# A change to a kernel

A Trainium2 kernel in Tile. Each change is traced through the code before it is run; then its result is given, and at the end why.

## The inputs

The reference program's inputs, by name, type and shape:

~~~text
x: float32 [8192, 32]
src: int32 [262144]
dst: int32 [262144]
edge_attr_32: float32 [262144, 32]
edge_attr_4: float32 [262144, 4]
edge_type_64: int32 [262144]
edge_weight: float32 [262144]
L0_gnn_weight: float32 [64, 32, 32]
L3_gnn_W1: float32 [32, 64]
L3_gnn_b1: float32 [64]
L3_gnn_W2: float32 [64, 256]
L3_gnn_b2: float32 [256]
L3_gnn_si_w0: float32 [8, 8]
L3_gnn_si_w1: float32 [8, 8]
~~~

## The kernel

This version passes the check below. Parts that the changes do not touch are left out, as marked.

~~~python
from contextlib import ExitStack
import numpy as np
import concourse.bacc as bacc
import concourse.bass as bass
import concourse.tile as tile
from concourse import mybir
from concourse._compat import with_exitstack
from concourse.bass_utils import run_bass_kernel_spmd
from concourse.masks import make_identity
FP = mybir.dt.float32
BF = mybir.dt.bfloat16
I32 = mybir.dt.int32
AF = mybir.ActivationFunctionType
OP = mybir.AluOpType
AX = mybir.AxisListType
PSUM = bass.MemoryType.PSUM
DRAM = bass.MemoryType.DRAM
P = 128
N = 8192
E = 262144
D = 32
R = 64
NB = N // P
# ... lines 24 to 27 left out
TT = E // P
GT = 8
GG = TT // GT
WS = N // GG
WT = 32
LC = 8
NC = E // P
TG = 4
# ... lines 36 to 38 left out
NG = NSLOT // GE
SG = 8
NSG = NG // SG
ST = SG * TG
NT = NSLOT // P
W = 40
BC = 16
CH = 64
CC = 512
NCC = P * D // CC
class Flow:
    def __init__(self, tc, engine, name):
        self.e, self.n, self.seen = engine, 0, {}
        self.sem = tc.alloc_semaphore(f"{name}_done")
    def after(self, *marks):
        for sem, n in filter(None, marks):
            if self.seen.get(id(sem), 0) < n:
                self.e.wait_ge(sem, n)
                self.seen[id(sem)] = n
        return self.e
    def mark(self, ins):
        ins.then_inc(self.sem, 1)
        self.n += 1
        self.seen_self = self.n
        return (self.sem, self.n)
class Landing:
    def __init__(self, tc, name):
        self.sem, self.n = tc.alloc_semaphore(name), 0
    def add(self, ins):
        ins.then_inc(self.sem, 16)
        self.n += 16
# ... lines 70 to 75 stand in the diff
    dram = ctx.enter_context(tc.tile_pool(name="fdram", bufs=1, space=DRAM))
    const = ctx.enter_context(tc.tile_pool(name="fconst", bufs=1))
# ... lines 78 to 123 stand in the diff
                v = v.rearrange("p (a b c) -> p a b c", b=shape[1], c=shape[2])
            elif len(shape) == 4:
                v = v.rearrange("p (a b c d) -> p a b c d", b=shape[1], c=shape[2], d=shape[3])
# ... lines 127 to 179 stand in the diff
                    c = (2 * k + h) * 512
# ... lines 181 to 234 stand in the diff
            lo, hi = 0, LC
            while 4 * (d0 + lo) + j < 0:
                lo += 1
            while 4 * (d0 + hi - 1) + j >= GG:
                hi -= 1
# ... lines 240 to 336 stand in the diff
    hs = cut(3, 512)
    si_s, sis = cut(P), cut(P)
    z = cut(NB, D)
    zx = cut(2, P)
    ef = cut(3, 2, 512)
    sh = cut(3, WT, 4)
    a0 = cut(2, WT, 16)
    vs = cut(WT, 8, 3)
    a1 = cut(WT, 8)
    vm = cut(2, WT, 3, 8)
    MW = 344
    NP, NO = 5, 5
    p = cut(NP, 4, MW)
    pr = cut(2, 4, 64)
    red = cut(2, 4, 8)
    oh = cut(NO, 4, P)
    r1 = cut(24)
    S.after(*free)
    V.after(*free)
    c_ld = Landing(tc, "ld_c")
    for q in range(4):
        c_ld.add(S.e.dma_start(w1_s[q * D:(q + 1) * D, :], w1))
    c_ld.add(S.e.dma_start(b1_s[0:64], b1))
    c_ld.add(S.e.dma_start(w2_s[0:65], w2))
    zm = V.mark(V.e.memset(si_s, 0.0))
    for k in range(3):
        hm = V.mark(V.e.memset(hs[64:65, k], 1.0))
    S.after(zm)
    for q in range(4):
        c_in = c_ld.add(S.e.dma_start(si_s[q * D:(q + 1) * D, q * D:(q + 1) * D], si))
    e_ld = [Landing(tc, f"ld_ef{k}") for k in range(3)]
# ... lines 368 to 374 stand in the diff
        S.after(ef_free[k], sh_free[k])
        e_in = e_ld[k].add(S.e.dma_start(ef[:, k], a["ea32"][:, 2 * s:2 * s + 2, :]))
        s_in = s_ld[k].add(S.e.dma_start(sh[:, k].rearrange("p t c -> p (t c)"),
# ... lines 378 to 384 stand in the diff
        u = s % 2
        V.after(b["s"])
        sm = V.mark(V.e.tensor_scalar(shv, shv, ALPHA, None, op0=OP.mult))
        V.after(landed, sm)
        xv = xg[:, k]
        v = xv[:, :, 8:].rearrange("p t (i m) -> p t i m", m=3)
        vmk = V.mark(V.e.tensor_tensor(vs, v, shv[:, :, None, 1:4].to_broadcast([P, WT, 8, 3]), op=OP.mult))
        V.e.tensor_tensor(a0[:, u, :, 0:8], xv[:, :, 0:8], shv[:, :, 0:1].to_broadcast([P, WT, 8]), op=OP.mult)
        V.e.tensor_tensor(vm[:, u].rearrange("p t m i -> p t i m"), v,
                          shv[:, :, None, 0:1].to_broadcast([P, WT, 8, 3]), op=OP.mult)
        V.after(vmk)
        rm = V.mark(V.e.tensor_reduce(a1, vs, AX.X, OP.add))
        V.after(rm)
        b["f"] = V.mark(V.e.tensor_scalar(a0[:, u, :, 8:16], a1, float(C110), None, op0=OP.mult))
    V.after(c_in)
    V.after(V.mark(V.e.tensor_scalar(sis, si_s, float(SI), None, op0=OP.mult)))
# ... lines 401 to 407 stand in the diff
    for j in range(NB // 4):
        xv = x_b[:, 4 * j:4 * j + 4, :].rearrange("p d f -> p (d f)")
        u = j % 2
        PE.after(zf[u])
        tm = PE.mark(PE.e.transpose(bank[:, 3 + u, 0:P], xv, ident))
        A.after(tm)
        am = A.mark(A.e.activation(zx[:, u], bank[:, 3 + u, 0:P], AF.Copy))
        PE.after(am, sv)
        pm = PE.mark(PE.e.matmul(bank[:, 5 + u, 0:P], zx[:, u], sis, start=True, stop=True))
        V.after(pm)
        zf[u] = zm = V.mark(V.e.tensor_add(z[:, 4 * j:4 * j + 4, :].rearrange("p d f -> p (d f)"),
                                           bank[:, 5 + u, 0:P], xv))
    PE.after(*zf)
    A.after(c_in, hm)
    h_free = zm
    w_free = [zm, zm]
    agg_free = [zm, zm]
    quad = {}
    w_mark = {}
    nxt = [0]
    done = 0
# ... lines 429 to 432 left out
    def hidden(q):
# ... lines 434 to 436 left out
        pm = PE.mark(PE.e.matmul(bank[0:64, 2, :], w1_s[r * D:(r + 1) * D, :],
# ... lines 438 to 445 left out
    for q in range(NQ + 4):
        if q + 1 < NQ:
            hidden(q + 1)
        if q < NQ:
            k, wp = w_bank()
            PE.after(quad[q]["h"], w_free[k])
            for t in range(4):
                ins = PE.e.matmul(wp[:, t, :], hs[0:65, q % 3, t * P:(t + 1) * P], w2_s[0:65], start=True, stop=True)
# ... lines 454 to 456 left out
        if 0 <= c < NQ:
            g = c // 2
            PE.after(quad[c + 2]["v"], agg_free[g % 2] if c % 2 == 0 else None)
            for t in range(4):
                ins = PE.e.matmul(bank[:, g % 2, 0:MW], oh[:, c % NO, t, :], p[:, c % NP, t, :],
                                  start=(c % 2 == 0 and t == 0), stop=(c % 2 == 1 and t == 3))
            quad[c]["a"] = PE.mark(ins)
        prev = (V.sem, V.n)
# ... lines 465 to 471 left out
        ins = None
        if 0 <= q - 2 < NQ:
            c = q - 2
            ins = V.e.tensor_tensor(p[:, c % NP, :, 320:344].rearrange("p t (o m) -> p t o m", m=3),
# ... lines 476 to 478 left out
        if 0 <= q - 1 < NQ:
            ins = V.e.tensor_reduce(red[:, (q - 1) % 2], pr[:, (q - 1) % 2].rearrange("p t (o i) -> p t o i", i=8),
                                    AX.X, OP.add)
        if q < NQ:
# ... lines 483 to 497 left out
            ins = one_hot(oh[:, q % NO], 4 * q, 4)
        if ins is not None:
# ... lines 500 to 504 left out
                if q % 8 == 7:
                    taken[batch[s]["xg"]] = d
            if 0 <= q - 2 < NQ and (q - 2) % 8 == 7:
                s = (q - 2) // 8
                sh_free[s % 3] = d
                if s + 3 < NS:
                    fetch(s + 3)
        c = q - 3
        if 0 <= c < NQ and c % 2 == 1:
            g = c // 2
            V.after(quad[c]["a"])
            V.e.tensor_reduce(win[:, g, 0:8], bank[:, g % 2, 0:128].rearrange("p (o k) -> p o k", k=16), AX.X, OP.add)
            rm = V.mark(V.e.tensor_reduce(r1, bank[:, g % 2, 128:320].rearrange("p (mo i) -> p mo i", i=8), AX.X, OP.add))
            V.after(rm)
            gm = V.mark(V.e.tensor_tensor(win[:, g, 8:].rearrange("p (o m) -> p o m", m=3),
                                          bank[:, g % 2, 320:344].rearrange("p (o m) -> p o m", m=3),
                                          r1.rearrange("p (m o) -> p o m", o=8), op=OP.add))
# ... lines 522 to 528 stand in the diff
    nc = tc.nc
    V, A, G, T = nc.vector, nc.scalar, nc.gpsimd, nc.tensor
    dram = ctx.enter_context(tc.tile_pool(name="dram", bufs=1, space=DRAM))
    const = ctx.enter_context(tc.tile_pool(name="const", bufs=1))
    recs = dram.tile([NSLOT, W], FP, name="recs")
    ytab = dram.tile([N * R, D], FP, name="ytab")
    xtabs = [dram.tile([N, D], FP, name=f"xtab{i}") for i in range(3)]
    parts = [dram.tile([NG, P, D], FP, name=f"parts{i}") for i in range(4)]
    ident = const.tile([P, P], FP, name="ident")
    make_identity(nc, ident)
    iota_n = const.tile([P, P], FP, name="iota_n")
    G.iota(iota_n, pattern=[[1, P]], base=0, channel_multiplier=0, allow_small_or_imprecise_dtypes=True)
    iota_p = const.tile([P, 1], FP, name="iota_p")
    G.iota(iota_p, pattern=[[0, 1]], base=0, channel_multiplier=1, allow_small_or_imprecise_dtypes=True)
    eps = const.tile([P, 1], FP, name="eps")
    V.memset(eps, EPS)
    ones_f = const.tile([P, P], FP, name="ones_f")
    V.memset(ones_f, 1.0)
    gsel = const.tile([P, 5, NB], FP, name="gsel")
    with ExitStack() as ph:
        big = ph.enter_context(tc.tile_pool(name="big", bufs=1))
        wk = ph.enter_context(tc.tile_pool(name="wk", bufs=2))
        rp = ph.enter_context(tc.tile_pool(name="rp", bufs=3))
        ps = ph.enter_context(tc.tile_pool(name="ps", bufs=1, space=PSUM))
# ... lines 553 to 561 left out
        V.tensor_scalar(bk_i, dst_i, 7, None, op0=OP.arith_shift_right)
        bk = big.tile([P, NC], BF, name="bk")
        V.tensor_copy(bk, bk_i)
        lo_i = big.tile([P, NC], I32, name="lo_i")
        V.tensor_scalar(lo_i, dst_i, 127, None, op0=OP.bitwise_and)
# ... lines 567 to 570 left out
        upper = big.tile([P, P], FP, name="upper")
        V.tensor_scalar(upper, iota_n, iota_p, None, op0=OP.is_gt)
# ... lines 573 to 585 left out
        T.matmul(nb_ps, cnt, ones_f, start=True, stop=True)
# ... lines 587 to 596 left out
        G.iota(gid, pattern=[[P, 5]], base=0, channel_multiplier=1, allow_small_or_imprecise_dtypes=True)
# ... lines 598 to 609 left out
        half = big.tile([P, NB, 2], FP, name="half")
        G.iota(half, pattern=[[2, NB], [0, 2]], base=0, channel_multiplier=0, allow_small_or_imprecise_dtypes=True)
        par_i = big.tile([P, 1], I32, name="par_i")
        G.iota(par_i, pattern=[[0, 1]], base=0, channel_multiplier=1)
        par_j = big.tile([P, 1], I32, name="par_j")
        V.tensor_scalar(par_j, par_i, 1, None, op0=OP.bitwise_and)
# ... lines 616 to 622 left out
        T.matmul(pre_ps, m2, pn, start=True, stop=True)
        pre = big.tile([P, 2], FP, name="pre")
# ... lines 625 to 635 left out
        V.tensor_scalar(s_(4), s_(3), float(GE), s_(2), op0=OP.mult, op1=OP.add)
# ... lines 637 to 640 left out
        G.iota(jv, pattern=[[1, half_ge]], base=0, channel_multiplier=0, allow_small_or_imprecise_dtypes=True)
        V.tensor_scalar(s_(7), par, float(half_ge), None, op0=OP.mult)
        jw = big.tile([P, half_ge], FP, name="jw")
        V.tensor_scalar(jw, jv, s_(7), None, op0=OP.add)
        used = big.tile([P, half_ge], FP, name="used")
        V.tensor_scalar(used, jw, s_(1), s_(6), op0=OP.is_lt, op1=OP.mult)
        ppos = big.tile([P, half_ge], I32, name="ppos")
        V.scalar_tensor_tensor(ppos, jw, s_(5), used, op0=OP.add, op1=OP.add)
# ... lines 649 to 657 left out
        G.iota(iota_b, pattern=[[1, NB], [0, BC]], base=0, channel_multiplier=0, allow_small_or_imprecise_dtypes=True)
        before = big.tile([P, BC, BC], BF, name="before")
        V.tensor_tensor(before, iota_n[:, :BC, None].to_broadcast([P, BC, BC]),
                        iota_n[:, None, :BC].to_broadcast([P, BC, BC]), op=OP.is_gt)
        w0_s = big.tile([D, R * D], FP, name="w0_s")
# ... lines 663 to 668 left out
            xT = wk.tile([D, P], FP, name="xT")
            A.activation(xT, tp, AF.Copy)
            yp = ps.tile([P, R * D], FP, name="py")
            for k in range(4):
                T.matmul(yp[:, k * 512:(k + 1) * 512], xT, w0_s[:, k * 512:(k + 1) * 512], start=True, stop=True)
            ys = wk.tile([P, R * D], FP, name="ys")
# ... lines 675 to 677 left out
        V.tensor_scalar(run, gstart, float(GE), None, op0=OP.mult)
# ... lines 679 to 686 left out
            rec = rp.tile([P, CH, W], FP, name="rec")
# ... lines 688 to 705 left out
                oh = wk.tile([P, NB, BC], BF, name="oh")
# ... lines 707 to 710 left out
                pp = ps.tile([P, 2, NB], FP, name="pp", bufs=2)
                T.matmul(pp[:, 0], upper_b, s, start=True, stop=True)
                T.matmul(pp[:, 1], ones_b, s, start=True, stop=True)
                base = wk.tile([P, NB], FP, name="base")
# ... lines 715 to 729 left out
    keep = ctx.enter_context(tc.tile_pool(name="keep", bufs=1))
# ... lines 731 to 736 left out
        G.indirect_dma_start(out=dest, out_offset=None, in_=table,
                             in_offset=bass.IndirectOffsetOnAxis(ap=idx, axis=0))
    def layer(l, table, x_in, x_out):
        with ExitStack() as ph:
            sb = ph.enter_context(tc.tile_pool(name=f"sb{l}", bufs=2))
            pst = ph.enter_context(tc.tile_pool(name=f"ps{l}", bufs=1, space=PSUM))
# ... lines 743 to 764 left out
                idx = sb.tile([P, ST], I32, name="idx", bufs=3)
                V.tensor_copy(idx, meta[:, ts, 1 if l == 0 else 0])
                xg = sb.tile([P, ST, D], FP, name="xg", bufs=3)
# ... lines 768 to 770 left out
                    msg = sb.tile([P, ST, D], FP, name="msg")
# ... lines 772 to 778 left out
                    oh = sb.tile([P, TG, P], FP, name="oh", bufs=4)
# ... lines 780 to 787 left out
        with ExitStack() as ph:
            sb = ph.enter_context(tc.tile_pool(name=f"ln{l}", bufs=2))
            pst = ph.enter_context(tc.tile_pool(name=f"lnps{l}", bufs=2, space=PSUM))
# ... lines 791 to 804 left out
                acc = pst.tile([NB, CC], FP, name="acc")
# ... lines 806 to 824 left out
                yc = sb.tile([NB, nn, D], FP, name="yc")
                V.tensor_sub(yc, y, st[:, 1, :, None].to_broadcast([NB, nn, D]))
                sq = sb.tile([NB, nn, D], FP, name="sq")
# ... lines 828 to 836 left out
    def edge_products(sb, pst, g, rc, xg, w1_s, b1_s, w2_s, hts):
# ... lines 838 to 847 left out
        vm = sb.tile([P, ST, 3, 8], FP, name="vm")
        V.tensor_tensor(vm.rearrange("p t m i -> p t (m i)").rearrange("p t (m i) -> p t i m", i=8), v,
                        sh[:, :, None, 0:1].to_broadcast([P, ST, 8, 3]), op=OP.mult)
        msg = sb.tile([P, ST, D], FP, name="msg")
# ... lines 852 to 892 left out
def gnn_kernel(ctx: ExitStack, tc, x, src, dst, ea32, ea4, et, ew, w0, w1, b1, w2, si, laid, out):
    nc = tc.nc
    keep = ctx.enter_context(tc.tile_pool(name="result", bufs=1))
    res, bad = in_order(tc, x, laid, w0, w1, b1, w2, si, keep)
    n_bad = nc.values_load(bad[0:1, 0:1], min_val=0, max_val=P)
    with tc.If(n_bad == 0) as fits:
        nc.sync.dma_start(out.rearrange("(d p) f -> p d f", p=P), res)
    with fits.Else():
        any_order(tc, x, src, dst, ea32, ea4, et, ew, w0, w1, b1, w2, si, out)
def kernel(**inputs):
    g = {k: np.asarray(v) for k, v in inputs.items()}
    w0 = g["L0_gnn_weight"].transpose(1, 0, 2).reshape(D, R * D)
    w2 = np.concatenate([g["L3_gnn_W2"], g["L3_gnn_b2"][None]]).reshape(65, 4, 8, 8)
    w2 = np.concatenate([
        w2[:, [0, 3]].transpose(0, 3, 1, 2).reshape(65, 128),
        w2[:, 1].transpose(0, 2, 1).reshape(65, 64),
        w2[:, 2].transpose(0, 2, 1).reshape(65, 64)], axis=1)
    si = np.zeros((D, D), g["L3_gnn_si_w0"].dtype)
    si[:8, :8] = g["L3_gnn_si_w0"]
    for m in range(3):
        si[8 + m::3, 8 + m::3] = g["L3_gnn_si_w1"]
    arrays = {
        "x": g["x"], "src": g["src"], "dst": g["dst"], "ea32": g["edge_attr_32"], "ea4": g["edge_attr_4"],
# ... lines 916 to 922 stand in the diff
    laid = {f"laid_{k}": np.ascontiguousarray(v) for k, v in laid.items()}
    nc = bacc.Bacc("TRN2", target_bir_lowering=False, num_devices=1)
    args = [nc.dram_tensor(k, v.shape, mybir.dt.from_np(v.dtype), kind="ExternalInput").ap()
            for k, v in arrays.items()]
    more = {k[5:]: nc.dram_tensor(k, v.shape, mybir.dt.from_np(v.dtype), kind="ExternalInput").ap()
            for k, v in laid.items()}
    out = nc.dram_tensor("out_x", (N, D), FP, kind="ExternalOutput").ap()
    with tile.TileContext(nc) as tc:
        gnn_kernel(tc, *args, more, out)
    r = run_bass_kernel_spmd(nc, [arrays | laid], core_ids=[0])
    return r.results[0]["out_x"]
~~~

## The check

Each version is built for the chip and then run in the instruction-level simulator with its race detector on. The run must end, and the outputs must be finite and agree with the reference within bounds. A version can fail by a data race, a semaphore race, a deadlock, NaN or inf, wrong values, a read of memory that it has not written, or a refusal by the build. The simulator fills memory that was never written with NaN and refuses most reads of bytes that still belong to an earlier tile. Tile gives a tile its slot at its first write; tiles of one tag take their slots in the order in which the code first writes them, while other ready work may be reordered; a deadlock over slots is found when the kernel is built.

## Change 1, to the kernel above

~~~diff
--- before.py
+++ after.py
@@ -70,6 +70,11 @@
         return (self.sem, self.n)
     def mark(self):
         return (self.sem, self.n)
+MS = 64
+RG = 4
+NU = N // 8
+CB = 256
+AW = 41200
 @with_exitstack
 def in_order(ctx: ExitStack, tc, x, a, w0, w1, b1, w2, si, keep):
     nc = tc.nc
@@ -78,46 +83,51 @@
     pool = ctx.enter_context(tc.tile_pool(name="fps", bufs=1, space=PSUM))
     m = {}
     m["ytab"] = dram.tile([N * R, D], FP, name="fytab")
-    m["xtabs"] = [dram.tile([N, D], FP, name=f"fxtab{i}") for i in range(3)]
+    m["xtab"] = dram.tile([N, D], FP, name="fxtab")
+    m["hist"] = dram.tile([8, GG + 4, 16], FP, name="fhist")
+    m["amat"] = dram.tile([P, NU * 512], FP, name="famat")
+    m["cmat"] = dram.tile([P, NU * 512], BF, name="fcmat")
     def sb(name, shape, dt=FP):
         m[name] = const.tile(shape, dt, name="f_" + name)
-    for name in ("x_a", "x_b"):
-        sb(name, [P, NB, D])
-    for name, dt in (("src", I32), ("row", I32), ("rel", FP), ("ew", FP)):
+    sb("x_b", [P, NB, D])
+    for name, dt in (("src", I32), ("row", I32), ("rel", FP)):
         sb(name, [P, TT], dt)
     sb("ident", [P, P])
     sb("shift", [P, 10 * WS])
     sb("iota_s", [P, P])
-    sb("eps", [P, 1])
-    sb("ones", [P, 1])
-    sb("ok", [P, 4])
-    sb("win", [P, GG, D])
-    sb("xg", [P, 4, WT, D])
+    sb("stack", [P, D])
+    sb("upper", [P, P])
+    sb("small", [P, 8])
     sb("lnf", [P, 3, LC * D])
     sb("lns", [P, 4, LC])
-    sb("arena", [P, 24 * 1024 - 512])
+    sb("arena", [P, AW])
     m["bank"] = pool.tile([P, 8, 512], FP, name="bank")
-    res = keep.tile([P, NB, D], FP, name="res")
+    res = keep.tile([P, NB, D], FP, name="x_a")
+    m["x_a"] = res
     bad = keep.tile([1, 1], I32, name="bad")
     with tc.tile_critical():
-        raw_layers(tc, x, a, w0, w1, b1, w2, si, m, res, bad)
+        raw_layers(tc, x, a, w0, w1, b1, w2, si, m, bad)
     return res, bad
-def raw_layers(tc, x, a, w0, w1, b1, w2, si, m, res, bad):
+def raw_layers(tc, x, a, w0, w1, b1, w2, si, m, bad):
     nc = tc.nc
     PE, V, A, G, S = (Flow(tc, e, n) for e, n in ((nc.tensor, "pe"), (nc.vector, "dve"), (nc.scalar, "act"),
                                                   (nc.gpsimd, "pool"), (nc.sync, "sp")))
     bank, arena = m["bank"], m["arena"]
-    x_a, x_b, src, row, rel, ew = (m[k] for k in ("x_a", "x_b", "src", "row", "rel", "ew"))
-    ident, shift, eps, ok, win, xg = (m[k] for k in ("ident", "shift", "eps", "ok", "win", "xg"))
-    ytab, xtabs = m["ytab"], m["xtabs"]
+    x_a, x_b, src, row, rel = (m[k] for k in ("x_a", "x_b", "src", "row", "rel"))
+    ident, shift, stack, small = (m[k] for k in ("ident", "shift", "stack", "small"))
+    iota_s = m["iota_s"]
+    ytab, xtab, hist, amat, cmat = (m[k] for k in ("ytab", "xtab", "hist", "amat", "cmat"))
     class Carve:
-        def __init__(self):
-            self.at = 0
-        def __call__(self, *shape, parts=P):
+        def __init__(self, at=0):
+            self.at = at
+        def __call__(self, *shape, dt=FP, parts=P):
             n = int(np.prod(shape))
-            v = arena[:parts, self.at:self.at + n]
-            self.at += n
-            assert self.at <= arena.shape[1], self.at
+            words = n if dt != BF else n // 2
+            v = arena[:parts, self.at:self.at + words]
+            if dt != FP:
+                v = v.bitcast(dt)
+            self.at += words
+            assert self.at <= AW, self.at
             if len(shape) == 2:
                 v = v.rearrange("p (a b) -> p a b", b=shape[1])
             elif len(shape) == 3:
@@ -127,53 +137,105 @@
             return v
     def load(q, sem, dest, source):
         return Landing(tc, sem).add(q.e.dma_start(dest, source))
+    def now(f):
+        return (f.sem, f.n)
+    def own(f, ins):
+        mk = f.mark(ins)
+        f.after(mk)
+        return mk
+    cut = Carve()
+    meta_l = cut(P, 32, dt=BF)
+    meta_k = cut(P, 32, dt=BF)
+    meta_w = cut(P, 32)
+    oh_l = cut(2, 16, P)
+    oh_k = cut(2, 16, 2, 64)
+    st_a = cut(2, 4, 2, 256)
+    st_c = cut(2, 4, 2, 256, dt=BF)
+    xg = cut(4, WT, D)
+    oh = cut(2, 16, P)
+    win = cut(GG, D)
+    end0 = cut.at
+    cut = Carve(8192)
+    rg = cut(64, MS, 3)
+    rgi = rg.rearrange("p a b c -> p (a b c)").bitcast(I32).rearrange("p (a b c) -> p a b c", b=MS, c=3)
+    oh_hi = Carve(8192)(512, 8, dt=BF)
+    oh_lo = Carve(8192 + 2048)(512, 16, dt=BF)
+    c8 = Carve(8192 + 2048 + 4096)(GG, 16, parts=8)
+    dg = Carve(8192 + 2048 + 4096 + 4096)
+    dg4, pre, idx, idx2 = dg(4, 64), dg(2, 64), dg(64, dt=I32), dg(64, dt=I32)
+    cut = Carve(8192 + 12288)
+    ys = cut(6, R * D)
+    xT = cut(NB // 4, P)
+    w0_s = cut(R * D)
+    digits = x_b.rearrange("p d f -> p (d f)")
+    hi_b = digits[:, 0:TT // 2].bitcast(BF)
+    lo_b = digits[:, TT // 2:TT].bitcast(BF)
+    tmp = Carve(end0)
+    iota = bank[:, 7, 0:P]
+    w_ps = bank[:, 7, P:P + 384]
     x_in = load(S, "ld_x", x_a, x.rearrange("(d p) f -> p d f", p=P))
-    cut = Carve()
-    w0_s = cut(R * D)
-    xT = cut(NB // 4, P)
-    ys = cut(2, 4, R * D)
-    tmp = [m["xg"].rearrange("p k t f -> p (k t f)")[:, k * TT:(k + 1) * TT].bitcast(I32) for k in range(2)]
-    base = m["win"].rearrange("p g f -> p (g f)")[:, 0:TT].rearrange("p (g t) -> p g t", t=GT)
     w_ld = Landing(tc, "ld_w0")
     for q in range(4):
         w_in = w_ld.add(A.e.dma_start(w0_s[q * D:(q + 1) * D, :], w0))
-    et_in = load(S, "ld_et", tmp[0], a["et"])
+    dsti = rel.bitcast(I32)
+    dst_in = load(S, "ld_dst", dsti, a["dst"])
+    row_in = load(S, "ld_et", row, a["et"])
     src_in = load(A, "ld_src", src, a["src"])
-    dst_in = load(S, "ld_dst", tmp[1], a["dst"])
-    ew_in = load(A, "ld_ew", ew, a["ew"])
-    iota = bank[:, 7, 0:P]
-    ids = m["shift"][:, 96:96 + P]
+    nxt = Carve(8192)(TT, dt=I32)
+    nxt_in = load(A, "ld_nxt", nxt, a["nxt"])
+    ids = shift[:, 96:96 + P]
     z0 = V.mark(V.e.memset(shift, 0.0))
-    g0 = G.mark(G.e.iota(m["iota_s"], pattern=[[1, P]], base=0, channel_multiplier=0,
+    g0 = G.mark(G.e.iota(iota_s, pattern=[[1, P]], base=0, channel_multiplier=0,
                          allow_small_or_imprecise_dtypes=True))
-    G.mark(G.e.memset(ident, 0.0))
-    G.after((G.sem, G.n))
+    own(G, G.e.memset(ident, 0.0))
     g1 = G.mark(G.e.affine_select(out=ident, in_=ident, compare_op=OP.not_equal, fill=1.0, base=0,
                                   pattern=[[-1, P]], channel_multiplier=1))
-    g2 = G.mark(G.e.iota(base, pattern=[[WS, GG], [0, GT]], base=-WS, channel_multiplier=0,
-                         allow_small_or_imprecise_dtypes=True))
+    base = Carve(8192 + 2048)(GG, GT, dt=I32)
+    g2 = G.mark(G.e.iota(base, pattern=[[WS, GG], [0, GT]], base=-WS, channel_multiplier=0))
+    upper = m["upper"]
+    own(G, G.e.memset(upper, 1.0))
+    g3 = G.mark(G.e.affine_select(out=upper, in_=upper, compare_op=OP.is_gt, fill=0.0, base=0,
+                                  pattern=[[1, P]], channel_multiplier=-1))
+    eps, ok = small[:, 0:1], small[:, 2:6]
     V.e.memset(eps, EPS)
-    V.e.memset(m["ones"], 1.0)
+    V.e.memset(small[:, 1:2], 1.0)
     V.after(g0)
-    V.e.tensor_copy(iota, m["iota_s"])
+    V.e.tensor_copy(iota, iota_s)
     V.after(g1, z0)
-    v_id = V.mark(V.e.tensor_copy(ids, ident))
+    V.e.tensor_copy(ids, ident)
+    for q in range(4):
+        V.e.tensor_copy(stack[q * D:(q + 1) * D, :], ident[q * D:(q + 1) * D, q * D:(q + 1) * D])
+    v_id = V.mark(V.e.memset(small[:, 6:8], 0.0))
     PE.after(x_in, g1)
     half = {}
     for j in range(NB // 4):
-        b = 6 + j % 2 if j % 2 == 0 else 5
+        b = 5 + j % 2
         PE.after(half.get(b))
         tm = PE.mark(PE.e.transpose(bank[:, b, 0:P], x_a[:, 4 * j:4 * j + 4, :].rearrange("p d f -> p (d f)"), ident))
         V.after(tm)
         half[b] = V.mark(V.e.tensor_copy(xT[:, j, :], bank[:, b, 0:P]))
-    xt_done = half[5]
-    y_ld = [[Landing(tc, f"st_y{k}{q}") for q in range(4)] for k in range(2)]
+    V.after(src_in, row_in)
+    r0 = own(V, V.e.scalar_tensor_tensor(row, src, float(R), row, op0=OP.mult, op1=OP.add))
+    V.after(dst_in, nxt_in, g2)
+    own(V, V.e.tensor_tensor(nxt, dsti, nxt, op=OP.is_gt))
+    V.e.tensor_reduce(ok[:, 2:3], nxt, AX.X, OP.max)
+    own(V, V.e.tensor_tensor(dsti, dsti, base.rearrange("p g t -> p (g t)"), op=OP.subtract))
+    own(V, V.e.tensor_scalar(nxt, dsti, 4, None, op0=OP.arith_shift_right))
+    own(V, V.e.tensor_scalar(base.rearrange("p g t -> p (g t)"), dsti, 15, None, op0=OP.bitwise_and))
+    V.e.tensor_copy(hi_b, nxt)
+    V.e.tensor_copy(lo_b, base.rearrange("p g t -> p (g t)"))
+    own(V, V.e.tensor_copy(rel, dsti))
+    V.e.tensor_reduce(ok[:, 0:1], rel, AX.X, OP.max)
+    own(V, V.e.tensor_reduce(ok[:, 1:2], rel, AX.X, OP.min))
+    y_ld = [Landing(tc, f"st_y{k}") for k in range(6)]
     PE.after(w_in, half[6], half[5])
     freed = [None] * 3
     n = 0
     for j in range(NB // 4):
-        for k in range(2):
-            for q in range(4):
+        for q in range(4):
+            u = (4 * j + q) % 6
+            ld = y_ld[u]
+            for k in range(2):
                 yp = bank[:, 2 * (n % 3):2 * (n % 3) + 2, :]
                 PE.after(freed[n % 3])
                 for h in range(2):
@@ -181,54 +243,62 @@
                     ins = PE.e.matmul(yp[:, h], xT[q * D:(q + 1) * D, j, :], w0_s[q * D:(q + 1) * D, c:c + 512],
                                       start=True, stop=True)
                 pm = PE.mark(ins)
-                o = ys[:, j % 2, q, k * 1024:(k + 1) * 1024]
-                yf = yp.rearrange("p h c -> p (h c)")
-                ld = y_ld[j % 2][q]
-                if q % 2:
-                    V.after(pm, ld.mark() if j > 1 else None)
-                    done = V.mark(V.e.tensor_copy(o, yf))
-                else:
-                    A.after(pm, ld.mark() if j > 1 else None)
-                    done = A.mark(A.e.activation(o, yf, AF.Copy))
+                Q = V if q % 2 else A
+                Q.after(pm, ld.mark() if ld.n else None)
+                o, yf = ys[:, u, k * 1024:(k + 1) * 1024], yp.rearrange("p h c -> p (h c)")
+                done = Q.mark(Q.e.tensor_copy(o, yf) if q % 2 else Q.e.activation(o, yf, AF.Copy))
                 freed[n % 3] = done
                 n += 1
-                if k == 1:
-                    d = 4 * j + q
-                    Q = S if q % 2 else A
-                    Q.after(done)
-                    ld.add(Q.e.dma_start(ytab[d * P * R:(d + 1) * P * R, :].rearrange("(p r) f -> p (r f)", p=P),
-                                         ys[:, j % 2, q, :]))
-    y_done = [ld.mark() for lds in y_ld for ld in lds]
-    V.after(src_in, et_in, dst_in, g2)
-    r0 = V.mark(V.e.scalar_tensor_tensor(row, src, float(R), tmp[0], op0=OP.mult, op1=OP.add))
-    V.after(V.mark(V.e.tensor_copy(rel, tmp[1])))
-    V.after(V.mark(V.e.tensor_sub(rel, rel, base.rearrange("p g t -> p (g t)"))))
-    V.e.tensor_reduce(ok[:, 0:1], rel, AX.X, OP.max)
-    V.after(V.mark(V.e.tensor_reduce(ok[:, 1:2], rel, AX.X, OP.min)))
-    V.after(V.mark(V.e.tensor_scalar(ok[:, 2:3], ok[:, 0:1], float(P - 1), None, op0=OP.is_gt)))
-    om = V.mark(V.e.tensor_scalar(ok[:, 3:4], ok[:, 1:2], 0.0, ok[:, 2:3], op0=OP.is_lt, op1=OP.max))
-    PE.after(om, *freed)
-    pm = PE.mark(PE.e.matmul(bank[0:1, 0, 0:1], ok[:, 3:4], m["ones"], start=True, stop=True))
-    V.after(pm)
-    setup = V.mark(V.e.tensor_copy(bad, bank[0:1, 0, 0:1]))
-    A.after(setup)
+            d = 4 * j + q
+            Q = S if q % 2 else A
+            Q.after(done)
+            ld.add(Q.e.dma_start(ytab[d * P * R:(d + 1) * P * R, :].rearrange("(p r) f -> p (r f)", p=P), ys[:, u, :]))
+    y_done = [ld.mark() for ld in y_ld]
     g_ld = [Landing(tc, f"gath{k}") for k in range(4)]
     state = {"n": 0}
     taken = [None] * 4
-    def gathers(table, idx, s):
+    def indirect(dest, table, ix):
+        return G.e.indirect_dma_start(out=dest, out_offset=None, in_=table,
+                                      in_offset=bass.IndirectOffsetOnAxis(ap=ix, axis=0))
+    def gathers(table, ix, s):
         k = state["n"] % 4
         state["n"] += 1
         G.after(taken[k])
         for t in range(WT):
-            G.e.indirect_dma_start(out=xg[:, k, t, :], out_offset=None, in_=table[:, :],
-                                   in_offset=bass.IndirectOffsetOnAxis(ap=idx[:, s * WT + t:s * WT + t + 1], axis=0)
-                                   ).then_inc(g_ld[k].sem, 16)
+            indirect(xg[:, k, t, :], table[:, :], ix[:, s * WT + t:s * WT + t + 1]).then_inc(g_ld[k].sem, 16)
         g_ld[k].n += 16 * WT
         return k, g_ld[k].mark()
     lnf, lns = m["lnf"], m["lns"]
-    x_st = [Landing(tc, f"st_x{l}") for l in range(3)]
+    x_st = Landing(tc, "st_x")
     ln_last = [None]
-    def normalize(l, c, acc, acc_free, wins, x_in, x_out):
+    def normalize(l, c, acc, pm, x_in, x_out, x3=None):
+        ds = slice(c * LC, (c + 1) * LC)
+        y, yc, sq = (lnf[:, k].rearrange("p (d f) -> p d f", f=D) for k in range(3))
+        V.after(pm, ln_last[0])
+        read = own(V, V.e.tensor_add(y, acc.rearrange("p (d f) -> p d f", f=D), x_in[:, ds, :]))
+        own(V, V.e.tensor_reduce(lns[:, 0], y, AX.X, OP.add))
+        own(V, V.e.tensor_scalar(lns[:, 1], lns[:, 0], 1.0 / D, None, op0=OP.mult))
+        vm = V.mark(V.e.tensor_sub(yc, y, lns[:, 1, :, None].to_broadcast([P, LC, D])))
+        A.after(vm)
+        V.after(A.mark(A.e.activation(sq, yc, AF.Square)))
+        A.after(V.mark(V.e.tensor_reduce(lns[:, 2], sq, AX.X, OP.add)))
+        V.after(A.mark(A.e.activation(lns[:, 0], lns[:, 2], AF.Sqrt, bias=eps, scale=1.0 / D)))
+        own(V, V.e.reciprocal(lns[:, 3], lns[:, 0]))
+        xo = x_out[:, ds, :]
+        ln_last[0] = V.mark(V.e.tensor_tensor(xo, yc, lns[:, 3, :, None].to_broadcast([P, LC, D]), op=OP.mult))
+        if x3 is not None:
+            r1, r2 = y, sq
+            V.after(ln_last[0])
+            own(V, V.e.tensor_copy(x3[:, ds, 0:D], xo))
+            own(V, V.e.tensor_sub(r1, xo, x3[:, ds, 0:D]))
+            own(V, V.e.tensor_copy(x3[:, ds, D:2 * D], r1))
+            own(V, V.e.tensor_sub(r2, r1, x3[:, ds, D:2 * D]))
+            ln_last[0] = V.mark(V.e.tensor_copy(x3[:, ds, 2 * D:], r2))
+        if l == 2:
+            S.after(ln_last[0])
+            x_st.add(S.e.dma_start(xtab.rearrange("(d p) f -> p d f", p=P)[:, ds, :], xo))
+        return read
+    def windows(c, acc, free):
         d0 = c * LC
         todo = []
         for j in [0, 1, 2, 3, -2, -1, 4]:
@@ -240,97 +310,290 @@
             if lo < hi:
                 todo.append((j, lo, hi))
         wv = win.rearrange("p (d j) f -> p d j f", j=4)
-        PE.after(acc_free, wins)
+        PE.after(*free)
         for n, (j, lo, hi) in enumerate(todo):
             g0 = 4 * (d0 + lo) + j
             ins = PE.e.matmul(acc[:, lo * D:hi * D].rearrange("p (d f) -> p d f", f=D),
                               shift[:, P - WS * j:2 * P - WS * j], wv[:, g0 // 4:g0 // 4 + hi - lo, g0 % 4, :],
                               start=(n == 0), stop=(n == len(todo) - 1))
-        pm = PE.mark(ins)
-        ds = slice(d0, d0 + LC)
-        y, yc, sq = (lnf[:, k].rearrange("p (d f) -> p d f", f=D) for k in range(3))
-        V.after(pm, ln_last[0])
-        read = V.mark(V.e.tensor_add(y, acc.rearrange("p (d f) -> p d f", f=D), x_in[:, ds, :]))
-        V.after(read)
-        V.after(V.mark(V.e.tensor_reduce(lns[:, 0], y, AX.X, OP.add)))
-        V.after(V.mark(V.e.tensor_scalar(lns[:, 1], lns[:, 0], 1.0 / D, None, op0=OP.mult)))
-        vm = V.mark(V.e.tensor_sub(yc, y, lns[:, 1, :, None].to_broadcast([P, LC, D])))
-        A.after(vm)
-        am = A.mark(A.e.activation(sq, yc, AF.Square))
-        V.after(am)
-        vm = V.mark(V.e.tensor_reduce(lns[:, 2], sq, AX.X, OP.add))
-        A.after(vm)
-        am = A.mark(A.e.activation(lns[:, 0], lns[:, 2], AF.Sqrt, bias=eps, scale=1.0 / D))
-        V.after(am)
-        V.after(V.mark(V.e.reciprocal(lns[:, 3], lns[:, 0])))
-        ln_last[0] = V.mark(V.e.tensor_tensor(x_out[:, ds, :], yc, lns[:, 3, :, None].to_broadcast([P, LC, D]),
-                                              op=OP.mult))
-        if l < 3:
-            S.after(ln_last[0])
-            x_st[l].add(S.e.dma_start(xtabs[l].rearrange("(d p) f -> p d f", p=P)[:, ds, :], x_out[:, ds, :]))
-        return read
+        return PE.mark(ins)
     def ready(c):
         return min(GG, 4 * (LC * (c + 1) - 1) + 5)
-    NS = TT // WT
-    cut = Carve()
-    oh = cut(2, WT, P)
-    msg = cut(2, WT, D)
-    oh_free = [None, None]
-    agg_free = [setup, setup]
-    acc_free = [setup, setup]
-    last_acc = 0
     def one_hot(o, t, n):
         return V.e.tensor_tensor(o, iota[:, None, :].to_broadcast([P, n, P]),
                                  rel[:, t:t + n, None].to_broadcast([P, n, P]), op=OP.is_equal)
-    for l, (table, x_in, x_out) in enumerate(((ytab, x_a, x_b), (xtabs[0], x_b, x_a), (xtabs[1], x_a, x_b))):
-        if l == 0:
-            G.after(setup, *y_done)
-            V.after(*y_done)
-        else:
-            G.after(x_st[l - 1].mark())
-        if l == 1:
-            V.after(ew_in)
-        done = 0
-        per = 512 // D
-        for s in range(NS):
-            k, landed = gathers(table, row if l == 0 else src, s)
-            o = s % 2
-            V.after(oh_free[o])
-            for t in range(0, WT, 16):
-                om = one_hot(oh[:, o, t:t + 16], s * WT + t, 16)
-            om = V.mark(om)
-            mv = xg[:, k]
-            if l == 1:
-                V.after(landed)
-                mv = msg[:, o]
-                taken[k] = om = V.mark(V.e.tensor_tensor(
-                    mv, xg[:, k], ew[:, s * WT:(s + 1) * WT, None].to_broadcast([P, WT, D]), op=OP.mult))
-            else:
-                PE.after(landed)
-            PE.after(om)
-            for t in range(WT):
-                g = (s * WT + t) // GT
+    v_set = now(V)
+    def count():
+        z = tmp(64, parts=8)
+        zm = V.mark(V.e.memset(z, 0.0))
+        S.after(zm)
+        h_ld = Landing(tc, "st_hist")
+        for g in (0, GG + 2):
+            h_ld.add(S.e.dma_start(hist[:, g:g + 2, :], z[:, 0:32].rearrange("p (g c) -> p g c", c=16)))
+        free, oh_done = None, None
+        for c in range(4):
+            ts = slice(512 * c, 512 * (c + 1))
+            V.after(oh_done)
+            V.e.tensor_tensor(oh_hi, iota[:, None, 0:8].to_broadcast([P, 512, 8]),
+                              hi_b[:, ts, None].to_broadcast([P, 512, 8]), op=OP.is_equal)
+            vm = V.mark(V.e.tensor_tensor(oh_lo, iota[:, None, 0:16].to_broadcast([P, 512, 16]),
+                                          lo_b[:, ts, None].to_broadcast([P, 512, 16]), op=OP.is_equal))
+            PE.after(vm, free, *freed)
+            for t in range(512):
+                g = t // GT
+                ins = PE.e.matmul(bank[0:8, 3 + g // 32, (g % 32) * 16:(g % 32) * 16 + 16], oh_hi[:, t, :], oh_lo[:, t, :],
+                                  start=(t % GT == 0), stop=(t % GT == GT - 1))
+            oh_done = PE.mark(ins)
+            A.after(oh_done)
+            free = A.mark(A.e.activation(c8[:, 64 * c:64 * (c + 1), :].rearrange("p (b g) c -> p b (g c)", b=2),
+                                         bank[0:8, 3:5, :], AF.Copy))
+        S.after(free)
+        hm = h_ld.add(S.e.dma_start(hist[:, 2:GG + 2, :], c8))
+        return hm
+    def begins(hm):
+        S.after(hm)
+        d_ld = Landing(tc, "ld_deg")
+        for i in range(4):
+            for h in range(2):
+                v = hist[2 * (3 - i) + h, i:i + GG, :].rearrange("(p b) c -> p b c", b=2)
+                dm = d_ld.add(S.e.dma_start(dg4[:, i, :].rearrange("p (b h c) -> p b h c", h=2, c=16)[:, :, h, :], v))
+        V.after(dm)
+        own(V, V.e.tensor_add(dg4[:, 0:2, :], dg4[:, 0:2, :], dg4[:, 2:4, :]))
+        own(V, V.e.tensor_add(dg4[:, 2, :], dg4[:, 0, :], dg4[:, 1, :]))
+        deg = dg4[:, 2, :]
+        own(V, V.e.tensor_copy(pre[:, 0, :], deg))
+        k = 1
+        f = 0
+        while k < 64:
+            V.e.tensor_copy(pre[:, 1 - f, 0:k], pre[:, f, 0:k])
+            own(V, V.e.tensor_add(pre[:, 1 - f, k:], pre[:, f, k:], pre[:, f, 0:64 - k]))
+            k *= 2
+            f = 1 - f
+        vm = own(V, V.e.tensor_sub(pre[:, 1 - f, :], pre[:, f, :], deg))
+        PE.after(vm, g3)
+        pm = PE.mark(PE.e.matmul(bank[:, 3, 0:1], upper, pre[:, f, 63:64], start=True, stop=True))
+        V.after(pm)
+        own(V, V.e.tensor_copy(small[:, 7:8], bank[:, 3, 0:1]))
+        own(V, V.e.tensor_scalar(idx, pre[:, 1 - f, :], small[:, 7:8], None, op0=OP.add))
+        own(V, V.e.tensor_scalar(idx2, idx, RG - 1, None, op0=OP.bitwise_and))
+        own(V, V.e.tensor_scalar(idx, idx, RG.bit_length() - 1, None, op0=OP.arith_shift_right))
+        im = own(V, V.e.tensor_tensor(pre[:, f, :], idx2, deg, op=OP.add))
+        own(V, V.e.tensor_reduce(ok[:, 3:4], pre[:, f, :], AX.X, OP.max))
+        own(V, V.e.tensor_scalar(ok[:, 0:1], ok[:, 0:1], float(P - 1), None, op0=OP.is_gt))
+        own(V, V.e.tensor_scalar(ok[:, 1:2], ok[:, 1:2], 0.0, ok[:, 0:1], op0=OP.is_lt, op1=OP.max))
+        own(V, V.e.tensor_scalar(ok[:, 2:3], ok[:, 2:3], 0.0, ok[:, 1:2], op0=OP.is_gt, op1=OP.max))
+        om = V.mark(V.e.tensor_scalar(ok[:, 3:4], ok[:, 3:4], float(MS), ok[:, 2:3], op0=OP.is_gt, op1=OP.max))
+        PE.after(om)
+        pm = PE.mark(PE.e.matmul(bank[0:1, 4, 0:1], ok[:, 3:4], small[:, 1:2], start=True, stop=True))
+        V.after(pm)
+        own(V, V.e.tensor_copy(bad, bank[0:1, 4, 0:1]))
+        return im
+    def records(im):
+        node = tmp(64)
+        nm = G.mark(G.e.iota(node, pattern=[[1, 64]], base=0, channel_multiplier=64,
+                             allow_small_or_imprecise_dtypes=True))
+        G.after(im)
+        r_ld = Landing(tc, "ld_rec")
+        for k in range(64):
+            rm = r_ld.add(indirect(rg[:, k].rearrange("p s f -> p (s f)"), a["rec"], idx[:, k:k + 1]))
+        return nm, node, rm
+    def slots(nm, node, rm):
+        V.after(nm, rm)
+        keyi, key = rgi[:, :, :, 1], rg[:, :, :, 1]
+        srci, srcf = rgi[:, :, :, 0], rg[:, :, :, 0]
+        hold = Carve(4096)(64, MS)
+        holdi = hold.rearrange("p a b -> p (a b)").bitcast(I32).rearrange("p (a b) -> p a b", b=MS)
+        own(V, V.e.tensor_copy(key, keyi))
+        V.e.tensor_scalar(holdi, srci, 7, None, op0=OP.arith_shift_right)
+        own(V, V.e.tensor_tensor(key, key, node[:, :, None].to_broadcast([P, 64, MS]), op=OP.subtract))
+        own(V, V.e.tensor_scalar(key, key, 0.0, 1000.0, op0=OP.not_equal, op1=OP.mult))
+        own(V, V.e.tensor_scalar(srci, srci, 127, None, op0=OP.bitwise_and))
+        V.e.tensor_copy(srcf, srci)
+        own(V, V.e.tensor_copy(hold, holdi))
+        vm = V.mark(V.e.tensor_tensor(key, key, hold, op=OP.add))
+        PE.after(vm)
+        free = [None] * 4
+        n = 0
+        for f, dest in ((0, meta_l), (1, meta_k), (2, meta_w)):
+            for k4 in range(8):
+                b = n % 4
+                n += 1
+                PE.after(free[b])
+                for k in range(4):
+                    kp = 4 * k4 + k
+                    ins = PE.e.transpose(bank[:, 3 + b, k * P:(k + 1) * P],
+                                         rg[:, 2 * kp:2 * kp + 2, :, f].rearrange("p h s -> p (h s)"), ident)
+                pm = PE.mark(ins)
+                A.after(pm)
+                free[b] = A.mark(A.e.activation(dest[:, :, 4 * k4:4 * k4 + 4].rearrange("p n k -> p k n"),
+                                                bank[:, 3 + b, :].rearrange("p (k n) -> p k n", n=P), AF.Copy))
+        return now(A)
+    oh_used = [None, None]
+    bank_free = [None, None]
+    st_ld = [Landing(tc, f"st_m{k}") for k in range(2)]
+    w_up = [None]
+    units = [0]
+    def matrices(i):
+        b, pp, k0 = i % 2, i // 2, 16 * (i % 2)
+        WB = 24
+        if i % WB == 0:
+            n = min(WB * 16, CB * 16 - i * 16)
+            own(V, V.e.tensor_copy(w_ps[:, 0:n], meta_w.rearrange("p n k -> p (n k)")[:, i * 16:i * 16 + n]))
+        V.after(oh_used[b])
+        own(V, V.e.tensor_tensor(oh_k[:, b, :, 0, :], iota[:, None, 0:64].to_broadcast([P, 16, 64]),
+                                 meta_k[:, pp, k0:k0 + 16, None].to_broadcast([P, 16, 64]), op=OP.is_equal))
+        V.e.tensor_tensor(oh_l[:, b], iota[:, None, :].to_broadcast([P, 16, P]),
+                          meta_l[:, pp, k0:k0 + 16, None].to_broadcast([P, 16, P]), op=OP.is_equal)
+        wo = (i % WB) * 16
+        vm = V.mark(V.e.tensor_tensor(oh_k[:, b, :, 1, :], oh_k[:, b, :, 0, :],
+                                      w_ps[:, wo:wo + 16, None].to_broadcast([P, 16, 64]), op=OP.mult))
+        PE.after(vm)
+        for q in range(4):
+            bk = 3 + 2 * (units[0] % 2)
+            PE.after(bank_free[units[0] % 2])
+            for j in range(4):
+                for h in range(2):
+                    hs_ = slice(64 * h, 64 * h + 64)
+                    ins = PE.e.matmul(bank[:, bk + h, :].rearrange("p (c s j) -> p c s j", s=64, j=4)[:, :, :, j],
+                                      oh_l[hs_, b, 4 * q + j, :], oh_k[hs_, b, 4 * q + j], start=True, stop=True)
+            pm = PE.mark(ins)
+            A.after(pm, st_ld[b].mark() if q == 0 and st_ld[b].n else None)
+            A.e.activation(st_c[:, b, q], bank[:, bk:bk + 2, 0:256], AF.Copy)
+            bank_free[units[0] % 2] = am = A.mark(A.e.activation(st_a[:, b, q], bank[:, bk:bk + 2, 256:512], AF.Copy))
+            units[0] += 1
+        oh_used[b] = pm
+        S.after(am)
+        st_ld[b].add(S.e.dma_start(amat[:, 2048 * i:2048 * (i + 1)], st_a[:, b].rearrange("p u h c -> p (u h c)")))
+        st_ld[b].add(S.e.dma_start(cmat[:, 2048 * i:2048 * (i + 1)], st_c[:, b].rearrange("p u h c -> p (u h c)")))
+    NS = TT // WT
+    oh_free = [None, None]
+    agg_free = [freed[0], freed[0]]
+    acc_free = [None]
+    G.after(r0, *y_done)
+    V.after(*y_done)
+    PE.after(*freed)
+    FIRST = 8
+    made = 0
+    done = 0
+    per = 512 // D
+    for s in range(NS):
+        if s == 0:
+            hm = count()
+        if s == 1:
+            im = begins(hm)
+        if s == 4:
+            nm, node, rm = records(im)
+        if s == 5:
+            am = slots(nm, node, rm)
+            V.after(am)
+        k, landed = gathers(ytab, row, s)
+        g0 = s * WT // GT
+        for h in range(2):
+            V.after(oh_free[h])
+            om = V.mark(one_hot(oh[:, h], s * WT + 16 * h, 16))
+            PE.after(landed, om)
+            for t in range(16):
+                g = (s * WT + 16 * h + t) // GT
                 bk = (g // per) % 2
                 if t % GT == 0 and g % per == 0:
                     PE.after(agg_free[bk])
                 c = g % per
-                ins = PE.e.matmul(bank[:, bk, c * D:(c + 1) * D], oh[:, o, t, :], mv[:, t, :],
+                ins = PE.e.matmul(bank[:, bk, c * D:(c + 1) * D], oh[:, h, t, :], xg[:, k, 16 * h + t, :],
                                   start=(t % GT == 0), stop=(t % GT == GT - 1))
-            oh_free[o] = pm = PE.mark(ins)
-            if l != 1:
-                taken[k] = pm
-            g += 1
-            if g % per == 0:
-                A.after(pm)
-                agg_free[bk] = am = A.mark(A.e.activation(win[:, g - per:g, :].rearrange("p g f -> p (g f)"),
-                                                          bank[:, bk, :], AF.Copy))
-                while done < NB // LC and ready(done) <= g:
-                    ac = 2 + last_acc % 2
-                    last_acc += 1
-                    acc_free[ac - 2] = normalize(l, done, bank[:, ac, 0:LC * D], acc_free[ac - 2], am, x_in, x_out)
-                    done += 1
+            oh_free[h] = pm = PE.mark(ins)
+        taken[k] = pm
+        g += 1
+        if g % per == 0:
+            A.after(pm)
+            agg_free[bk] = am = A.mark(A.e.activation(win[:, g - per:g, :].rearrange("p g f -> p (g f)"),
+                                                      bank[:, bk, :], AF.Copy))
+            while done < NB // LC and ready(done) <= g:
+                pm = windows(done, bank[:, 2, 0:LC * D], (acc_free[0], am))
+                acc_free[0] = normalize(0, done, bank[:, 2, 0:LC * D], pm, x_a, x_b)
+                done += 1
+        if s >= FIRST:
+            upto = min(CB, (s - FIRST + 1) * CB // (NS - FIRST - 1))
+            while made < upto:
+                matrices(made)
+                made += 1
+    stored = [ld.mark() for ld in st_ld]
     cut = Carve()
-    free = [oh_free[0], oh_free[1], ln_last[0]]
+    buf = [cut(16384), cut(16384)]
+    x3 = cut(NB, 3 * D, dt=BF)
+    sums = cut(2, 512)
+    end = (now(PE), now(V), now(A), *stored)
+    S.after(*end)
+    V.after(now(PE), now(A))
+    A.after(now(PE), now(V))
+    buf_free = [None, None]
+    m_ld = [Landing(tc, f"ld_m{k}") for k in range(2)]
+    seq = [(1, c) for c in range(32)] + [(2, c) for c in range(16)]
+    land = {}
+    def bring(n):
+        if n < len(seq):
+            l, c = seq[n]
+            b = n % 2
+            S.after(buf_free[b])
+            if l == 1:
+                land[n] = m_ld[b].add(S.e.dma_start(buf[b], amat[:, c * 16384:(c + 1) * 16384]))
+            else:
+                land[n] = m_ld[b].add(S.e.dma_start(buf[b].bitcast(BF), cmat[:, c * 32768:(c + 1) * 32768]))
+    bring(0)
+    bring(1)
+    PE.after(ln_last[0])
+    sum_bank = [None, None]
+    sum_free = [None, None]
+    out_free = [None, None]
+    pend = None
+    outs = [0]
+    def turn(l, c, n, am):
+        nb = 2 if l == 1 else 4
+        kk = 128 if l == 1 else 96
+        o = outs[0] % 2
+        d0 = c * nb % LC
+        PE.after(am, out_free[o] if d0 == 0 else None)
+        for d in range(nb):
+            ins = PE.e.matmul(bank[:, 2 + o, (d0 + d) * D:(d0 + d + 1) * D], sums[0:kk, n % 2, d * P:(d + 1) * P],
+                              stack[0:kk, :], start=True, stop=True)
+        sum_free[n % 2] = pm = PE.mark(ins)
+        if d0 + nb == LC:
+            out_free[o] = normalize(l, c * nb // LC, bank[:, 2 + o, 0:LC * D], pm, x_b if l == 1 else x_a,
+                                    x_a if l == 1 else x_b, x3 if l == 1 else None)
+            outs[0] += 1
+    for n, (l, c) in enumerate(seq):
+        b = n % 2
+        nn = 256 if l == 1 else 512
+        if n == 32:
+            turn(*pend)
+            pend = None
+            PE.after(ln_last[0])
+        PE.after(land[n], sum_bank[b])
+        mv = (buf[b] if l == 1 else buf[b].bitcast(BF)).rearrange("p (u h s j) -> p s u h j", h=2, s=64, j=4)
+        for s in range(64):
+            if l == 1:
+                q = s % 4
+                ins = PE.e.matmul(bank[q * D:(q + 1) * D, b, 0:256].rearrange("p (u h j) -> p u h j", h=2, j=4),
+                                  x_b[:, s, :], mv[:, s], start=(s < 4), stop=(s >= 60), tile_position=(0, q * D))
+            else:
+                ins = PE.e.matmul(bank[0:96, b, 0:512].rearrange("p (u h j) -> p u h j", h=2, j=4),
+                                  x3[:, s, :], mv[:, s], start=(s == 0), stop=(s == 63))
+        buf_free[b] = pm = PE.mark(ins)
+        bring(n + 2)
+        kk = 128 if l == 1 else 96
+        A.after(pm, sum_free[b])
+        sum_bank[b] = am = A.mark(A.e.activation(
+            sums[0:kk, b, 0:nn].rearrange("p (u j h) -> p u h j", h=2, j=4),
+            bank[0:kk, b, 0:nn].rearrange("p (u h j) -> p u h j", h=2, j=4), AF.Copy))
+        if pend:
+            turn(*pend)
+        pend = (l, c, n, am)
+    turn(*pend)
+    cut = Carve()
+    xg = cut(4, WT, D)
+    win = cut(GG, D)
+    free = [now(PE), now(V), now(A)]
+    taken[:] = [None] * 4
+    G.after(*free)
     w1_s = cut(64)
     b1_s = cut(1)
     w2_s = cut(256)
@@ -368,7 +631,7 @@
     s_ld = [Landing(tc, f"ld_sh{k}") for k in range(3)]
     ef_free, sh_free = [None] * 3, [None] * 3
     NQ = TT // 4
-    G.after(x_st[2].mark())
+    G.after(x_st.mark())
     batch = {}
     def fetch(s):
         k = s % 3
@@ -378,7 +641,7 @@
                                          a["ea4"][:, 4 * s * WT:4 * (s + 1) * WT]))
         batch[s] = dict(e=e_in, s=s_in)
     def factors(s):
-        k, landed = gathers(xtabs[2], src, s)
+        k, landed = gathers(xtab, src, s)
         b = batch[s]
         b["xg"] = k
         shv = sh[:, s % 3]
@@ -401,7 +664,7 @@
     fetch(0)
     fetch(1)
     fetch(2)
-    PE.after(*free, *agg_free)
+    PE.after(*free)
     A.after(*free)
     sv = (V.sem, V.n)
     zf = [None, None]
@@ -522,7 +785,8 @@
             agg_free[g % 2] = gm
             while done < NB // LC and ready(done) <= g + 1:
                 k, wp = w_bank()
-                w_free[k] = normalize(3, done, bank[:, 3 + 2 * k, 0:LC * D], w_free[k], gm, z, res)
+                acc = bank[:, 3 + 2 * k, 0:LC * D]
+                w_free[k] = normalize(3, done, acc, windows(done, acc, (w_free[k], gm)), z, x_a)
                 done += 1
 @with_exitstack
 def any_order(ctx: ExitStack, tc, x, src, dst, ea32, ea4, et, ew, w0, w1, b1, w2, si, out):
@@ -916,7 +1180,11 @@
         "et": g["edge_type_64"], "ew": g["edge_weight"], "w0": w0, "w1": g["L3_gnn_W1"],
         "b1": g["L3_gnn_b1"].reshape(64, 1), "w2": w2, "si": si,
     }
-    laid = {k: arrays[k].reshape(TT, P).T for k in ("src", "dst", "et", "ew")}
+    laid = {k: arrays[k].reshape(TT, P).T for k in ("src", "dst", "et")}
+    laid["nxt"] = np.append(arrays["dst"][1:], arrays["dst"][-1:]).reshape(TT, P).T
+    rec = np.stack([arrays["src"], arrays["dst"], arrays["ew"].view(np.int32)], axis=1)
+    rec = np.concatenate([rec, np.tile(np.array([0, N, 0], np.int32), (MS, 1))]).view(np.float32).reshape(-1, RG * 3)
+    laid["rec"] = np.concatenate([rec[k:k + E // RG + 1] for k in range(MS // RG)], axis=1)
     laid["ea4"] = arrays["ea4"].reshape(TT, P, 4).transpose(1, 0, 2).reshape(P, TT * 4)
     laid["ea32"] = arrays["ea32"].reshape(P, 4, 512, D).transpose(1, 3, 0, 2).reshape(P, P, 512)
     arrays = {f"in_{k}": np.ascontiguousarray(v) for k, v in arrays.items()}
~~~

### Trace

1. The diff in order.
   - New constants: MS=64, RG=4, NU, CB, AW=41200.
   - Tiles: x_a becomes `res`; ew, win, xg and ok leave the pool; stack, upper, small and the DRAM hist, amat and cmat arrive.
   - `Carve` gets a start offset and a dtype; several carves overlay the arena.
   - Setup: digits hi_b and lo_b in x_b; ys has six slots; y_ld has six semaphores.
   - `normalize` is split from `windows`; it takes x3.
   - New stages: count (banks 3 and 4), begins, records (64 indirect gathers), slots (banks 3 to 6), matrices (banks 3 to 6, w_ps in bank 7).
   - Layers 1 and 2 become streamed matmuls from amat and cmat. Layer 3 recarves xg and win and gathers from xtab.
   - The host adds nxt and rec and drops laid ew.

2. Space, in bytes per partition.
   - x_b 8192; src, row, rel 24576; ident 512; shift 320*4=1280; iota_s 512; stack 128; upper 512; small 32. Subtotal 35744.
   - lnf 3072, lns 128, arena 41200*4=164800. Subtotal 203744.
   - x_a in keep 8192, bad padded to 32. Total 211968.
   - The Trainium skill's SBUF page gives about 208 KiB usable. The sum is roughly 1,000 below, so it fits.

3. Arena map, in words.
   - First carve: meta_l 0-2048, meta_k 2048-4096, meta_w 4096-8192, oh_l to 12288, oh_k to 16384, st_a to 20480, st_c to 22528, xg to 26624, oh to 30720, win to 38912 (end0).
   - Overlay: rg 8192-20480; oh_hi 8192-10240; oh_lo 10240-14336; c8 14336-18432; dg from 18432.
   - Then ys 20480-32768, xT to 34816, w0_s to 36864. tmp takes 64 words twice from 38912, below 41200.

4. Setup overlays. nxt (8192-10240) and base (10240-12288) are read on V into hi_b and lo_b before count overwrites them, and each step goes through `own`. Does a gather overwrite ys while stores read it? `G.after(r0, *y_done)` and `V.after(*y_done)` close that for xg and oh. win covers xT and w0_s; A writes it only after a pm whose PE work follows all the y matmuls, and PE matmuls complete in order. iota in bank 7 is the one PSUM input of each tensor_tensor using it, the other being SBUF, so those operands are legal.

5. count. For c=0, t=0..511, g=0..63, the outputs are banks 3 and 4, columns (g%32)*16. `PE.after(vm, free, *freed)` orders PE after the previous evacuation and after the y copies from banks 3 to 5. c=3 writes c8 groups 192-255. The three hist stores reach 48, and `hm` waits for 48 before the eight reads in begins. x_b is first rewritten by normalize once g reaches 48, in trip s=11, long after hi_b and lo_b are read. This closes.

6. begins. dg carves dg4 256 words, 18432-18688; pre 128 words, to 18816; `idx` 64 words, 18816-18880; `idx2` to 18944. The scan has k=1,2,4,8,16,32, each with `own`. The last V writes to idx precede `im`, and `G.after(im)` orders the Pool queue after them. So idx is ready before the first gather.

7. records, with the overlay in mind. `rm = r_ld.add(indirect(rg[:, k]..., a["rec"], idx[:, k:k + 1]))` runs for k=0..63 with no wait between trips. Question: does any destination touch idx?
   - rg row k is MS*3=192 words from 8192+192k.
   - k=0 writes 8192-8384: oh_hi, dead by then.
   - k=32 writes 14336-14528: c8, whose store has landed through hm.
   - k=53 writes 18368-18560: dg4's start, already consumed.
   - k=54 writes 18560-18752: dg4 and part of pre.
   - k=55 writes 8192+10560=18752 to 18944. This covers all of idx and idx2.
   - k=56 to 63 then still read idx[:, 56:57] to idx[:, 63:64], in the bytes gather 55 fills.

8. Could something separate these? The carve arithmetic is rechecked: `Carve(8192 + 2048 + 4096 + 4096)` is 18432, and I32 counts one word per element, so idx does lie inside rg. The only wait in `records` is `G.after(im)`; `r_ld` is waited on later, in slots, by `V.after(nm, rm)`. Gather 55's data are written by DMA engines after issue, while the offset reads of gathers 56 to 63 come from the same Pool queue. The skill's DMA page says that sharing an engine or queue does not order a DMA that reads what an earlier one writes; the completion semaphore does, and none is awaited here. The accesses are unordered. If the write lands first, gather 56 takes a record word as a row index, giving a wrong row or one out of bounds. Order of landing settles the symptom, not the race.

9. slots. hold at 4096-8192 is meta_w's space; V folds it into key before the transposes, and A writes meta_w only after their pm. Banks 3 to 6 cycle through `free[b]`. The records carry N as padding key, and the rec slices end at 15+65537=65552 rows, which equals (E+64)/4. No fault here apart from step 7's data.

10. matrices. Row tiles h=0 and h=1 go to different banks, bk and bk+1, so no two row tiles share a bank; bank_free guards reuse by A. `A.after(pm, st_ld[b].mark()...)` covers staging reuse. oh_k's multiply by w_ps has one PSUM input. st_c overlies ys, but PE has waited on gathers issued after y_done, and A waits on PE.

11. Layers 1 and 2. `S.after(*end)` includes both staging stores, so amat and cmat are stored before bring(0). x3 (32768-35840) and sums overlie win; V and A wait on PE and each other first. Layer 1 uses four column tiles, start for s<4, one per 32-partition quadrant. `PE.after(ln_last[0])` at n=32 orders x3. Layer 3's `G.after(*free)` and `G.after(x_st.mark())` order the reused arena and xtab. These close.

12. Forecast. Step 7 is present on every build: the indices of the record gathers lie in the destination of gather 55, with eight later gathers still to read them and nothing between. The detector should report it in trip s=4, before the layer outputs exist. An out-of-range index or wrong values are the alternatives if the race were not reported. A data race is expected.

Verdict before the run: it fails with a data race (chance of passing: 6 in 100).

### Result

The version failed with a data race.

~~~text
RaceCondition: Single-core race (core 0)
WRITE(f_arena_83) without proper synchronization with prior op READ(f_arena_83) which is DVE instruction #134, but this WRITE is only synchronized with DVE instructions through #133. The current op is SDMA packets on SWDGE queue 0 (qPoolDynamic) engines 0,1,2,3,4,5,6,7,8,9,10,11,12,13,14,15 (#182 on engine 0).
Prior Instruction I-3312 : DVE TensorReduce wait:S[dve_done]>=111 out=[dt.float32@f_small_80_set+5:[[8, 128], [1, 1]]] in=[dt.float32@f_arena_83_set+18688:[[41200, 128], [1, 64]]] op=AluOpType.max axis=AxisListType.X  update:S[dve_done]++1
Current Instruction I-3897 :  PL DMACopy out=[dt.float32@f_arena_83_set+18560:[[41200, 128], [1, 192]]] in=[dt.float32@laid_rec_set:[[192, 65537], [1, 192]], dt.int32@f_arena_83_set+18870:[[41200, 128], [1, 1]], R[Pool_last_index_3895]] queue=qPoolDynamic mode=Copy oob_is_err=True cce_op=AluOpType.bypass single_packet=False ant_dge_precooked=False  update:S[ld_rec]+=16
~~~

## Trying a fix

The WRITE is record gather 54: 192 words from 18560, with its offset in word 18870, `idx[:, 54:55]`. The READ, DVE #134, takes 64 words from 18688. `pre` starts there and `f` is 0 again after six scan steps, so this is the `tensor_reduce` into `ok[:, 3:4]`, issued after `im`. `G.after(im)` reaches only #133. Step 7 found the overlay and its hazard on `idx`, but missed this reader of `pre`. `dg = Carve(8192 + 2048 + 4096 + 4096)` puts all four scratch tiles at 18432 to 18944, inside `rg`, 8192 to 20480. A later mark would order only this pair; gather 55 would still overwrite indices that gathers 56 to 63 read. A repair can keep the scratch, `idx` above all, outside `rg` until the gathers land.

~~~diff
--- before.py
+++ after.py
@@ -162,5 +162,5 @@
     oh_lo = Carve(8192 + 2048)(512, 16, dt=BF)
     c8 = Carve(8192 + 2048 + 4096)(GG, 16, parts=8)
-    dg = Carve(8192 + 2048 + 4096 + 4096)
+    dg = Carve(end0 + 128)
     dg4, pre, idx, idx2 = dg(4, 64), dg(2, 64), dg(64, dt=I32), dg(64, dt=I32)
     cut = Carve(8192 + 12288)
~~~

The first carve ends at 38912, and `tmp` uses 128 words for `z` and `node`. The scratch then takes 39040 to 39552, below `AW` = 41200, and meets neither `rg` nor any tile live during layer 0. The carve of layers 1 and 2 ends at 36864, and that of layer 3 at 33785. SBUF use is unchanged. The remaining risk is a later fault in slots, matrices or the streamed layers, which the early stop could have hidden. Chance of passing: 77 in 100.

The patched version failed with a data race.

~~~text
RaceCondition: Single-core race (core 0)
WRITE(bank_84) without proper synchronization with prior op READ(bank_84) which is DVE instruction #253, but this WRITE is only synchronized with DVE instructions through #251.
Prior Instruction I-6816 : DVE TensorTensor out=[dt.float32@f_arena_83_set+14400:[[41200, 128], [128, 16], [1, 64]]] in=[dt.float32@f_arena_83_set+14336:[[41200, 128], [128, 16], [1, 64]], dt.float32@bank_84_set+4080:[[4096, 128], [1, 16], [0, 64]]] op=AluOpType.mult  update:S[dve_done]++1
Current Instruction I-6870 : DVE TensorCopy out=[dt.float32@bank_84_set+3712:[[4096, 128], [1, 384]]] in=[dt.float32@f_arena_83_set+4480:[[41200, 128], [1, 384]]]  update:S[dve_done]++1
~~~

### A second try, on top of the first

The first fault is gone: the run passes the record gathers, and a second fault that the first hid now shows. The READ, DVE #253, takes bank word 4080. `w_ps` starts at 7 * 512 + 128 = 3712, so `wo` is 368 = 23 * 16: this is the multiply of `matrices(23)`. The WRITE is the copy of `matrices(24)`, which refills 384 words of `w_ps` from `meta_w`, word 4096 + 384 = 4480. Between them V waits for nothing that covers #253. The newest wait, `V.after(oh_used[b])` for i = 23, rests on PE work of i = 21 and reaches only #251. `own` waits after the copy, not before it. The copy itself set the fault off; each refill, every `WB` = 24 calls, needs a wait for V's last mark first.

~~~diff
--- before.py
+++ after.py
@@ -439,4 +439,5 @@
         if i % WB == 0:
             n = min(WB * 16, CB * 16 - i * 16)
+            V.after(now(V))
             own(V, V.e.tensor_copy(w_ps[:, 0:n], meta_w.rearrange("p n k -> p (n k)")[:, i * 16:i * 16 + n]))
         V.after(oh_used[b])
~~~

The multiply is V's last marked instruction or comes before it, so `V.after(now(V))` waits for all readers of the old `w_ps`. The mark already exists and V alone raises it, so no deadlock can follow. The other same-engine rewrites printed in the change, in `begins`, `slots`, `count` and `normalize`, follow an `own`, `ln_last` or a PE wait. Still open are the streamed layers and the recarved layer 3, which no run has yet reached. Chance of passing: 76 in 100.

The patched version passed the check.

The runs confirm both moves: with `dg` at `end0 + 128` the gather report went, and with `V.after(now(V))` as well the version passed; it was not run on a chip. Both patches cure and keep every stage; the second adds only a wait of V for its own last mark at 11 refills. The second cause errs in "The newest wait, `V.after(oh_used[b])`": the newest is inside the `own` on `oh_k` at i = 23, which is instruction #251. The wait resting on i = 21 reaches only #245, the multiply of that call: `matrices(22)` is #246 to #248, and the two `one_hot` calls of trip s = 13 are #249 and #250.

## Why change 1 failed

The deciding rule is the message's: a write needs proper synchronization, such as a wait, covering the earlier read. `G.after(im)` hands over the mark of an add, and the `tensor_reduce` into `ok[:, 3:4]` comes after it. Before the change there were no record gathers and no degree scratch for them to meet.

On a chip nothing orders the pair either, though the reduce has 54 gathers' head start. The same overlay lets gather 55 overwrite `idx` before gathers 56 to 63 read it; the Trainium skill's DMA page says a shared queue does not order those, so harm is possible there if gather 55 lands early.

The second fault falls under the same rule within one engine: the detector does not take DVE program order as cover for a refill of `w_ps` over a read still unwaited. The calls between refills never rewrite `w_ps`, so only every 24th needed the wait. The kernel before the change had no `w_ps`.

The trace in hindsight. Step 7 decided the case by placing `dg` inside `rg`, but the reported pair differs from the one it named. It printed "k=54 writes 18560-18752: dg4 and part of pre" without asking who still read `pre`, and step 6 stopped at `im` and passed over the reduce behind it. Step 4's "each step goes through `own`" is too wide: the copies into `hi_b` and `lo_b` are plain `V.e.tensor_copy` calls, marked only by the `own` on the copy after them.

The index fault was in the failing code and went unreported because gather 54 came first; the patched version does not have it, since `dg` lies beyond `rg`. Step 10 checked that the multiply by `w_ps` had one PSUM input and missed the refill over its last reader, which the second run reported. The patched version passed, so the check finds no fault in the later stages, which the first run did not reach.

To carry over. When scratch is overlaid with a DMA destination in a hand-carved arena, compute each transfer's word range and check that the wait before it covers the last reader and the last writer of every scratch tile in it, including instructions issued after the mark that is handed over. Ask the same of a buffer that one engine both reads and refills: a wait after the refill does not cover the readers before it.
